# A change to a kernel

A Trainium2 kernel in Tile for eight cores. Each change is traced through the code before it is run; then its result is given, and at the end why.

## The inputs

From the reference program:

~~~python
kernel_name = 'mk_adaln_d1_jaxref_r8_c2e7fd'
_drawn_inputs = setup_float32
def setup_float32(seed: int=0):
    np.random.seed(seed)
    _w = jnp.asarray
    def _L0_attn_setup():
        import jax, jax.numpy as jnp
        import numpy as np
        B, L, C = (2, 512, 128)
        H, WIN = (16, 128)
        D = C // H
        key = jax.random.key(0)
        ks = jax.random.split(key, 9)
        s = 0.02
        return {'x': jax.random.normal(ks[0], (B, L, C), jnp.float32), 'wq': jax.random.normal(ks[1], (C, C), jnp.float32) * s, 'bq': jnp.zeros((C,), jnp.float32), 'wk': jax.random.normal(ks[2], (C, C), jnp.float32) * s, 'bk': jnp.zeros((C,), jnp.float32), 'wv': jax.random.normal(ks[3], (C, C), jnp.float32) * s, 'bv': jnp.zeros((C,), jnp.float32), 'wo': jax.random.normal(ks[4], (C, C), jnp.float32) * s, 'bo': jnp.zeros((C,), jnp.float32)}
    _L0_attn_in = _L0_attn_setup()
    def _L0_ffn_setup():
        import jax, jax.numpy as jnp
        import numpy as np
        W_SCALE = 0.02
        TOP_K = 2
        key = jax.random.key(0)
        ks = jax.random.split(key, 5)
        B, S, H, I, E = (2, 128, 128, 512, 8)
        return {'x': jax.random.normal(ks[0], (B, S, H), dtype=jnp.float32), 'gate': jax.random.normal(ks[1], (H, E), dtype=jnp.float32) * W_SCALE, 'experts_w1': jax.random.normal(ks[2], (E, H, I), dtype=jnp.float32) * W_SCALE, 'experts_w2': jax.random.normal(ks[3], (E, I, H), dtype=jnp.float32) * W_SCALE, 'experts_w3': jax.random.normal(ks[4], (E, H, I), dtype=jnp.float32) * W_SCALE}
    _L0_ffn_in = _L0_ffn_setup()
    _L0_c = _w((lambda *s: np.random.randn(*s).astype(np.float32) * 0.05)(8, 128))
    _L0_wmod = _w((lambda *s: np.random.randn(*s).astype(np.float32) * 0.05)(128, 6 * 128) * 128 ** (-0.5))
    _d = {'L0_attn_x': _L0_attn_in['x'], 'L0_attn_wq': _L0_attn_in['wq'], 'L0_attn_bq': _L0_attn_in['bq'], 'L0_attn_wk': _L0_attn_in['wk'], 'L0_attn_bk': _L0_attn_in['bk'], 'L0_attn_wv': _L0_attn_in['wv'], 'L0_attn_bv': _L0_attn_in['bv'], 'L0_attn_wo': _L0_attn_in['wo'], 'L0_attn_bo': _L0_attn_in['bo'], 'L0_ffn_gate': _L0_ffn_in['gate'], 'L0_ffn_experts_w1': _L0_ffn_in['experts_w1'], 'L0_ffn_experts_w2': _L0_ffn_in['experts_w2'], 'L0_ffn_experts_w3': _L0_ffn_in['experts_w3'], 'L0_c': _L0_c, 'L0_wmod': _L0_wmod}
    _x0 = _d['L0_attn_x']
    _d['L0_attn_x'] = jax.random.normal(jax.random.fold_in(jax.random.key(0), 1), (8, 256, 128), dtype=_x0.dtype)
    del _x0
    return _d
def setup_float32(seed=0):
    import zlib
    import numpy as np
    out = dict(_drawn_inputs(seed))
    spreads = {'L0_attn_bq': (0.0, 0.8),
     'L0_attn_bk': (0.0, 0.8),
     'L0_attn_bv': (0.0, 0.8),
     'L0_attn_bo': (0.0, 0.323)}
    factors = {'L0_attn_wq': 8.0,
     'L0_attn_wk': 8.0,
     'L0_attn_wv': 8.0,
     'L0_attn_wo': 8.0,
     'L0_ffn_gate': 8.0,
     'L0_ffn_experts_w1': 8.0,
     'L0_ffn_experts_w2': 8.0,
     'L0_ffn_experts_w3': 8.0}
    for name, (base, spread) in spreads.items():
        noise = np.random.default_rng([zlib.crc32(name.encode()), seed]).standard_normal(out[name].shape)
        drawn = base * np.exp(spread * noise) if base else spread * noise
        out[name] = jnp.asarray(drawn.astype(out[name].dtype))
    for name, factor in factors.items():
        out[name] = (out[name] * factor).astype(out[name].dtype)
    return out
def setup_inputs():
    return {k: jnp.asarray(v).astype(jnp.bfloat16) for k, v in setup_float32(0).items()}
~~~

## The kernel

This version passes the check below.

~~~python
from contextlib import ExitStack
import ml_dtypes
import numpy as np
import concourse.bass as bass
import concourse.tile as tile
from concourse import mybir
dt = mybir.dt
BF, F32 = dt.bfloat16, dt.float32
AF = mybir.ActivationFunctionType
OP = mybir.AluOpType
ALL = ("core_a", "core_b", "hbm")
def input_shard_spec():
    return {"L0_attn_x": (ALL, None, None), "L0_c": (ALL, None)}
C_ID, C_MJ, C_ON, C_MM, C_N = 0, 128, 132, 260, 516
def _consts():
    t = np.zeros((128, C_N), np.float32)
    i = np.arange(128)
    t[:, C_ID:C_ID + 128] = np.eye(128)
    for j in range(4):
        t[:, C_ON + 32 * j + 8 * j:C_ON + 32 * j + 8 * j + 8] = 1.0
        t[:, C_MJ + j] = (i % 32) // 8 == j
    t[:, C_MM:C_MM + 128] = i[:, None] <= i[None, :]
    t[:, C_MM + 128:C_MM + 256] = i[:, None] >= i[None, :]
    t[64:, C_MM:C_MM + 64] = t[64:, C_MM + 192:C_MM + 256]
    return t.astype(ml_dtypes.bfloat16)
def _counts():
    q = np.arange(256)
    r = np.concatenate([np.zeros(256), np.where(q < 128, 128 - q, q - 127)])
    return r[None].astype(ml_dtypes.bfloat16)
def kernel(tc: tile.TileContext, ins: dict, outs: list) -> None:
    nc = tc.nc
    V, S, G, T = nc.vector, nc.scalar, nc.gpsimd, nc.tensor
    out = outs[0]
    I = {k[3:]: v[:] for k, v in ins.items()}
    cdram = nc.inline_tensor(_consts(), name="ktable")
    ndram = nc.inline_tensor(_counts(), name="kcounts")
    with ExitStack() as st:
        sb = st.enter_context(tc.tile_pool(name="sb", bufs=1))
        pp = st.enter_context(tc.tile_pool(name="pp", bufs=1, space=bass.MemoryType.PSUM))
        def t_(name, shape, d=F32):
            return sb.tile(shape, d, name=name)
        def bank(name, shape):
            return pp.tile(shape, F32, name=name, tag="bank", bufs=7)
        every = [t_("every%d" % t, [128, 8, 128], BF) for t in range(2)]
        cc = st.enter_context(tc.collective(replica_groups=[list(range(8))], shared_outs=[e[:] for e in every], sems=2))
        st.enter_context(tc.manual_schedule())
        col = lambda a: a.rearrange("(k o) -> k o", o=1)
        row = lambda a: a.rearrange("(o k) -> o k", o=1)
        xi = t_("xi", [128, 2, 128], BF)
        nc.sync.dma_start(xi[:], I["attn_x"].rearrange("b (p t) c -> p (b t) c", t=2))
        ccol = t_("ccol", [128, 1], BF)
        nc.sync.dma_start(ccol[:], I["c"].rearrange("o k -> k o"))
        wmod = t_("wmod", [128, 768], BF)
        nc.sync.dma_start(wmod[:], I["wmod"])
        kt = t_("kt", [128, C_N], BF)
        nc.sync.dma_start(kt[:], cdram[:, :])
        wqkv = t_("wqkv", [128, 4, 128], BF)
        for i, n in enumerate(("wk", "wq", "wv")):
            nc.sync.dma_start(wqkv[:, i], I["attn_" + n])
        bcol = t_("bcol", [128, 2], BF)
        for i, n in enumerate(("bk", "bq")):
            nc.sync.dma_start(bcol[:, i:i + 1], col(I["attn_" + n]))
        bvrow = t_("bvrow", [1, 128], BF)
        nc.sync.dma_start(bvrow[:], row(I["attn_bv"]))
        cnt = t_("cnt", [1, 512], BF)
        nc.sync.dma_start(cnt[:], ndram[:, :])
        bocol = t_("bocol", [128, 1], BF)
        nc.sync.dma_start(bocol[:], col(I["attn_bo"]))
        nc.sync.dma_start(wqkv[:, 3], I["attn_wo"])
        xs = t_("xs", [128, 2, 128], BF)
        nc.sync.dma_start(xs[:], I["attn_x"].rearrange("b (t p) c -> p (b t) c", t=2))
        gate = t_("gate", [128, 8], BF)
        nc.sync.dma_start(gate[:], I["ffn_gate"])
        w1 = t_("w1", [128, 8, 512], BF)
        w3 = t_("w3", [128, 8, 512], BF)
        w2 = t_("w2", [128, 8, 4, 128], BF)
        for e in range(0, 8, 4):
            r = slice(e, e + 4)
            nc.sync.dma_start(w2[:, r], I["ffn_experts_w2"][r].rearrange("e (p q) h -> p e q h", q=4))
            nc.sync.dma_start(w1[:, r], I["ffn_experts_w1"][r].rearrange("e h i -> h e i"))
            nc.sync.dma_start(w3[:, r], I["ffn_experts_w3"][r].rearrange("e h i -> h e i"))
        warm = t_("warm", [128, 512], BF)
        V.memset(warm[:], 0.0)
        mhalf = t_("mhalf", [128, 2])
        V.memset(mhalf[:], -0.5)
        onesr = t_("onesr", [1, 256], BF)
        V.memset(onesr[:], 1.0)
        ones32 = t_("ones32", [128, 128])
        G.memset(ones32[:], 1.0)
        vm = t_("vm", [128, 2, 4 * 136], BF)
        G.memset(vm[:], 0.0)
        io = t_("io", [128, 8])
        G.iota(io[:], pattern=[[1, 8]], base=0, channel_multiplier=0, allow_small_or_imprecise_dtypes=True)
        pnd = pp.tile([128, 2, 256], F32, name="pnd", tag="nd", bufs=1)
        def dummy(n, w=256):
            for _ in range(n):
                T.matmul(pnd[:].rearrange("p a q -> p (a q)")[:, 0:w], lhsT=warm[:, 0:128], rhs=warm[:, 0:w], start=True, stop=True)
        dummy(16)
        def stats(srcs, mv):
            s6 = t_("s6", [128, len(srcs), 6])
            for k, src in enumerate(srcs):
                V.bn_stats(s6[:, k], src)
            for k in range(len(srcs)):
                V.bn_aggr(mv[:, k], s6[:, k])
        def rsqrt(mv, n):
            rs = t_("rs", [128, n])
            V.tensor_scalar(out=rs[:], in0=mv[:, 0:n, 1], scalar1=1e-5, scalar2=None, op0=OP.add)
            G.tensor_tensor(out=rs[:], in0=rs[:], in1=mhalf[:, 0:n], op=OP.pow)
            return rs
        def normed(src, mv, k, rs):
            hn = t_("hn", [128, 128])
            V.tensor_scalar(out=hn[:], in0=src, scalar1=mv[:, k, 0:1], scalar2=rs[:, k:k + 1], op0=OP.subtract, op1=OP.mult)
            return hn
        sb_tile = sb.tile
        uid = [0]
        def t_(name, shape, d=F32):
            uid[0] += 1
            return sb_tile(shape, d, name="%s_%d" % (name, uid[0]))
        mv1 = t_("mv1", [128, 2, 2])
        stats([xi[:, t] for t in range(2)], mv1)
        rs1 = rsqrt(mv1, 2)
        th = t_("th", [128, 1])
        S.activation(th[:], ccol[:], AF.Tanh, scale=0.5)
        scf = t_("scf", [128, 1])
        c2 = t_("c2", [128, 1])
        V.tensor_scalar(out=c2[:], in0=ccol[:], scalar1=0.5, scalar2=None, op0=OP.mult)
        V.scalar_tensor_tensor(out=scf[:], in0=th[:], scalar=1.0, in1=c2[:], op0=OP.add, op1=OP.mult)
        sch = t_("sch", [128, 2], BF)
        V.tensor_copy(out=sch[:, 0:1], in_=scf[:])
        V.tensor_tensor(out=sch[:, 1:2], in0=scf[:], in1=sch[:, 0:1], op=OP.subtract)
        pm = bank("pm", [128, 6])
        for i in range(6):
            for s in range(2):
                T.matmul(pm[:, i:i + 1], lhsT=wmod[:, 128 * i:128 * i + 128], rhs=sch[:, s:s + 1], start=s == 0, stop=s == 1)
        hn1 = [normed(xi[:, t], mv1, t, rs1) for t in range(2)]
        mod = t_("mod", [128, 6])
        V.tensor_copy(out=mod[:], in_=pm[:])
        V.tensor_scalar(out=mod[:, 1::3], in0=mod[:, 1::3], scalar1=1.0, scalar2=None, op0=OP.add)
        idf = t_("idf", [128, 128])
        S.copy(idf[:], kt[:, C_ID:C_ID + 128])
        wf = t_("wf", [128, 3, 128])
        for i in range(3):
            S.copy(wf[:, i], wqkv[:, i])
        mj = t_("mj", [128, 4])
        S.mul(mj[:], kt[:, C_MJ:C_MJ + 4], float(1.0 / np.sqrt(8.0)))
        bqk = t_("bqk", [128, 2])
        S.copy(bqk[:], bcol[:])
        hT = t_("hT", [128, 256])
        kT = t_("kT", [128, 256])
        qm = t_("qm", [128, 4, 256])
        pts = [bank("pt", [128, 128]) for t in range(2)]
        for t in range(2):
            T.transpose(pts[t][:], hn1[t][:], idf[:])
        hTv = hT[:].rearrange("c (p t) -> c t p", t=2)
        V.tensor_scalar(out=hTv[:, 0], in0=pts[0][:], scalar1=mod[:, 1:2], scalar2=mod[:, 0:1], op0=OP.mult, op1=OP.add)
        S.activation(hTv[:, 1], pts[1][:], AF.Identity, scale=mod[:, 1:2], bias=mod[:, 0:1])
        dummy(2, 512)
        pqs, pks = [None, None], [None, None]
        def proj_in(i, t):
            p = bank("pi", [128, 128])
            T.matmul(p[:], lhsT=wf[:, i], rhs=hT[:, 128 * t:128 * t + 128], start=True, stop=True)
            (pks, pqs)[i][t] = p
        def kcopy(t):
            S.activation(kT[:, 128 * t:128 * t + 128], pks[t][:], AF.Identity, bias=bqk[:, 0:1])
        def qmask(t, lo, hi):
            n = hi - lo
            V.scalar_tensor_tensor(out=qm[:, :, 128 * t + lo:128 * t + hi],
                                   in0=pqs[t][:, lo:hi].rearrange("c (o q) -> c o q", o=1).to_broadcast([128, 4, n]),
                                   scalar=bqk[:, 1:2], in1=mj[:].rearrange("c (j o) -> c j o", o=1).to_broadcast([128, 4, n]),
                                   op0=OP.add, op1=OP.mult)
        gc = t_("gc", [128, 3])
        sg2 = t_("sg2", [128, 2])
        ga2 = mod[:, 2::3]
        V.tensor_scalar(out=sg2[:], in0=ga2, scalar1=0.0, scalar2=2.0, op0=OP.is_ge, op1=OP.mult)
        V.tensor_scalar(out=sg2[:], in0=sg2[:], scalar1=1.0, scalar2=None, op0=OP.subtract)
        V.tensor_tensor(out=gc[:, 0:2], in0=ga2, in1=sg2[:], op=OP.mult)
        V.scalar_tensor_tensor(out=gc[:, 0:2], in0=gc[:, 0:2], scalar=0.25, in1=sg2[:], op0=OP.max, op1=OP.mult)
        proj_in(0, 0)
        kcopy(0)
        proj_in(1, 0)
        qmask(0, 64, 128)
        proj_in(0, 1)
        kcopy(1)
        proj_in(1, 1)
        dummy(2, 512)
        qmask(0, 0, 64)
        qmask(1, 0, 128)
        V.tensor_tensor(out=gc[:, 2:3], in0=gc[:, 0:1], in1=bocol[:], op=OP.mult)
        dg = t_("dg", [128, 3, 128])
        ex = t_("ex", [128, 4, 4, 2, 4, 64], BF)
        rden = t_("rden", [128, 256])
        aT = t_("aT", [128, 256])
        QR = [slice(64 * w, 64 * w + 64) for w in range(4)]
        def score(w):
            qb = w // 2
            if w == 3:
                tl = [bank("ps", [128, 4, 64]) for _ in range(4)]
                for g in range(4):
                    pr = slice(32 * g, 32 * g + 32)
                    T.matmul(tl[g][:], lhsT=kT[pr, 128:256], rhs=qm[pr, :, QR[3]], start=True, stop=True, skip_group_check=True)
                return tl
            tl = [bank("ps", [128, 2, 4, 64]) for g in range(4)]
            for g in range(4):
                pr = slice(32 * g, 32 * g + 32)
                T.matmul(tl[g][:, 0], lhsT=kT[pr, 128 * qb:128 * qb + 128], rhs=qm[pr, :, QR[w]], start=True, stop=True,
                         skip_group_check=True)
            for g in range(4):
                pr = slice(32 * g, 32 * g + 32)
                if w == 0:
                    T.matmul(tl[g][0:64, 1], lhsT=kT[pr, 128:192], rhs=qm[pr, :, QR[0]], start=True, stop=True, skip_group_check=True,
                             tile_position=(32 * g, 0))
                    T.matmul(tl[g][64:128, 1], lhsT=kT[pr, 64:128], rhs=qm[pr, :, QR[3]], start=True, stop=True, skip_group_check=True,
                             tile_position=(32 * g, 64))
                else:
                    kb = 1 - qb
                    T.matmul(tl[g][:, 1], lhsT=kT[pr, 128 * kb:128 * kb + 128], rhs=qm[pr, :, QR[w]], start=True, stop=True,
                             skip_group_check=True)
            return tl
        def exps(w, tl):
            if w == 3:
                for g in range(4):
                    S.activation(ex[:, 3, g, 0], tl[g][:], AF.Exp)
                return
            for g in range(4):
                S.activation(ex[:, w, g], tl[g][:], AF.Exp)
        def mask(w):
            e = ex[:, w, :, 1]
            V.tensor_tensor(out=e, in0=e, in1=kt[:, C_MM + 64 * w:C_MM + 64 * w + 64].rearrange("p (a b q) -> p a b q", a=1, b=1)
                            .to_broadcast([128, 4, 4, 64]), op=OP.mult)
        def av(qs, sl, kp, kb, qw, stop):
            n = len(qs)
            r = slice(64 * qs[0], 64 * qs[0] + 64 * n)
            for j in range(4):
                for k in range(2):
                    for g in range(4):
                        lh = vm[kp, kb, 128 * j + 32 * g:128 * j + 32 * g + 32] if k == 0 else kt[kp, C_ON + 32 * j:C_ON + 32 * j + 32]
                        T.matmul(pnd[32 * g:32 * g + 32, k, r], lhsT=lh, rhs=ex[kp, qw:qw + n, g, sl, j], start=False,
                                 stop=stop and j == 3, skip_group_check=True, tile_position=(kp.start, 32 * g))
        KA, KL, KH = slice(0, 128), slice(0, 64), slice(64, 128)
        def norm_a(w):
            r = QR[w]
            V.reciprocal(rden[:, r], pnd[:, 1, r])
            V.tensor_tensor(out=aT[:, r], in0=pnd[:, 0, r], in1=rden[:, r], op=OP.mult)
        def value(kb):
            pv = bank("pv", [128, 128])
            T.matmul(pv[:], lhsT=hT[:, 128 * kb:128 * kb + 128], rhs=wf[:, 2], start=True, stop=False)
            T.matmul(pv[:], lhsT=onesr[:, 0:128], rhs=bvrow[:], start=False, stop=True)
            V.tensor_copy(
                out=vm[:, kb].rearrange("p (j x) -> p j x", x=136)[:, :, 0:128].rearrange("p j (g y) -> p j g y", y=32)[:, :, :, 0:8],
                in_=pv[:].rearrange("p (g j d) -> p j g d", g=4, j=4))
        tl1 = score(1)
        exps(1, tl1)
        value(0)
        value(1)
        T.matmul(pnd[:].rearrange("p a q -> p (a q)"), lhsT=onesr[:, 0:128], rhs=cnt[:], start=True, stop=False, skip_group_check=True)
        for i in range(3):
            V.tensor_scalar(out=dg[:, i], in0=idf[:], scalar1=gc[:, i:i + 1], scalar2=None, op0=OP.mult)
        tl0 = score(0)
        exps(0, tl0)
        mask(1)
        av([1], 1, KA, 1, 1, False)
        tl2 = score(2)
        exps(2, tl2)
        pg = bank("pg", [128, 3, 128])
        T.matmul(pg[:].rearrange("p a c -> p (a c)"), lhsT=ones32[:], rhs=dg[:].rearrange("p a c -> p (a c)"), start=True, stop=True)
        gg = t_("gg", [128, 3, 128])
        V.tensor_copy(out=gg[:], in_=pg[:])
        gbb = t_("gbb", [128, 128], BF)
        G.tensor_copy(out=gbb[:], in_=gg[:, 1])
        wog = t_("wog", [128, 128])
        G.tensor_tensor(out=wog[:], in0=wqkv[:, 3], in1=gg[:, 0], op=OP.mult)
        xb = t_("xb", [128, 2, 128])
        G.tensor_tensor(out=xb[:, 0], in0=xs[:, 0], in1=gg[:, 2], op=OP.add)
        G.tensor_tensor(out=xb[:, 1], in0=xs[:, 1], in1=gg[:, 2], op=OP.add)
        gatef = t_("gatef", [128, 8])
        G.tensor_copy(out=gatef[:], in_=gate[:])
        w2g = t_("w2g", [128, 2, 4, 128], BF)
        def scale_w2(e):
            for h in range(2):
                r = slice(2 * h, 2 * h + 2)
                G.tensor_tensor(out=w2g[:, e - 6, r], in0=w2[:, e, r],
                                in1=gbb[:].rearrange("p (o c) -> p o c", o=1).to_broadcast([128, 2, 128]), op=OP.mult)
        h2b = [t_("h2b", [128, 128], BF) for t in range(2)]
        h2f = [t_("h2f", [128, 128]) for t in range(2)]
        x2 = [t_("x2", [128, 128]) for t in range(2)]
        rwt = [t_("rwt", [128, 8]) for t in range(2)]
        def proj(t):
            py = bank("py", [128, 128])
            T.matmul(py[:], lhsT=aT[:, 128 * t:128 * t + 128], rhs=wog[:], start=True, stop=True)
            V.tensor_tensor(out=x2[t][:], in0=py[:], in1=xb[:, t], op=OP.add)
            mv = t_("mv", [128, 1, 2])
            stats([x2[t][:]], mv)
            return mv, rsqrt(mv, 1)
        def norm2(t, mv, rs):
            hn = normed(x2[t][:], mv, 0, rs)
            pt = bank("pt", [128, 128])
            T.transpose(pt[:], hn[:], idf[:])
            if t == 0:
                S.activation(h2b[t][:], pt[:], AF.Identity, scale=mod[:, 4:5], bias=mod[:, 3:4])
            V.tensor_scalar(out=h2f[t][:], in0=pt[:], scalar1=mod[:, 4:5], scalar2=mod[:, 3:4], op0=OP.mult, op1=OP.add)
            if t == 1:
                V.tensor_copy(out=h2b[t][:], in_=h2f[t][:])
        def route_a(t):
            pl = bank("pl", [128, 8])
            lg, mx, mi = t_("lg", [128, 8]), t_("mx", [128, 8]), t_("mi", [128, 8], dt.uint32)
            dm, mif = t_("dm", [128, 1]), t_("mif", [128, 2])
            T.matmul(pl[:], lhsT=h2f[t][:], rhs=gatef[:], start=True, stop=True)
            V.tensor_copy(out=lg[:], in_=pl[:])
            V.max(mx[:], lg[:])
            V.tensor_tensor(out=dm[:], in0=mx[:, 1:2], in1=mx[:, 0:1], op=OP.subtract)
            V.max_index(mi[:], mx[:], lg[:])
            V.tensor_copy(out=mif[:], in_=mi[:, 0:2])
            return dm, mif
        def route_b(t, dm, mif):
            tw, rw = t_("tw", [128, 2]), t_("rw", [128, 8])
            S.activation(dm[:], dm[:], AF.Tanh, scale=0.5)
            V.tensor_scalar(out=tw[:, 0:1], in0=dm[:], scalar1=-0.5, scalar2=0.5, op0=OP.mult, op1=OP.add)
            V.tensor_scalar(out=tw[:, 1:2], in0=dm[:], scalar1=0.5, scalar2=0.5, op0=OP.mult, op1=OP.add)
            V.tensor_scalar(out=rw[:], in0=io[:], scalar1=mif[:, 0:1], scalar2=tw[:, 0:1], op0=OP.is_equal, op1=OP.mult)
            V.tensor_scalar(out=rwt[t][:], in0=io[:], scalar1=mif[:, 1:2], scalar2=tw[:, 1:2], op0=OP.is_equal, op1=OP.mult)
            V.tensor_tensor(out=rwt[t][:], in0=rwt[t][:], in1=rw[:], op=OP.add)
        res = [t_("res", [128, 128], BF) for t in range(2)]
        hid = {}
        def up_pe(t, e):
            ps = [bank("pu", [128, 4, 128]) for _ in range(2)]
            for p, w in zip(ps, (w1, w3)):
                for q in range(4):
                    T.matmul(p[:, q], lhsT=w[:, e].rearrange("h (p q) -> h q p", q=4)[:, q], rhs=h2b[t][:], start=True, stop=True)
            return ps
        def act(t, e, ps):
            sg = sb.tile([128, 4, 128], BF, name="sg", tag="sg", bufs=3)
            h = sb.tile([128, 4, 128], BF, name="hid", tag="hid", bufs=3)
            S.activation(sg[:], ps[0][:], AF.Silu)
            V.tensor_tensor(out=h[:], in0=sg[:], in1=ps[1][:], op=OP.mult)
            hid[t, e] = h
        acc = [t_("acc", [128, 128]) for t in range(2)]
        def down(t, e):
            po = bank("po", [128, 128])
            own = t == 1 and e >= 6
            for q in range(4):
                T.matmul(po[:], lhsT=hid[t, e][:, q], rhs=w2g[:, e - 6, q] if own else w2[:, e, q], start=q == 0, stop=q == 3)
            if own:
                V.scalar_tensor_tensor(out=res[t][:] if e == 7 else x2[t][:], in0=po[:], scalar=rwt[t][:, e:e + 1], in1=x2[t][:], op0=OP.mult, op1=OP.add)
                return
            if e == 0:
                S.activation(acc[t][:], po[:], AF.Copy, scale=rwt[t][:, e:e + 1])
                return
            eo = sb.tile([128, 128], F32, name="eo", tag="eo", bufs=3)
            S.activation(eo[:], po[:], AF.Copy, scale=rwt[t][:, e:e + 1])
            G.tensor_tensor(out=acc[t][:], in0=eo[:], in1=acc[t][:], op=OP.add)
            if e == (7 if t == 0 else 5):
                G.tensor_tensor(out=acc[t][:], in0=acc[t][:], in1=gg[:, 1], op=OP.mult)
                G.tensor_tensor(out=(res if t == 0 else x2)[t][:], in0=acc[t][:], in1=x2[t][:], op=OP.add)
        av([0, 1], 0, KA, 0, 0, False)
        mask(0)
        av([0], 1, KL, 1, 0, True)
        norm_a(1)
        norm_a(0)
        tl3 = score(3)
        exps(3, tl3)
        av([3], 1, KH, 0, 0, False)
        st0 = proj(0)
        tb = t_("tb", [1, 1])
        S.activation(tb[:], ex[0:1, 3, 3, 0, 3, 63:64], AF.Silu)
        mask(2)
        av([2], 1, KA, 0, 2, False)
        av([2, 3], 0, KA, 1, 2, True)
        norm2(0, *st0)
        norm_a(2)
        norm_a(3)
        ups = {0: up_pe(0, 0)}
        r0 = route_a(0)
        ups[1] = up_pe(0, 1)
        act(0, 0, ups[0])
        st1 = proj(1)
        ups[2] = up_pe(0, 2)
        act(0, 1, ups[1])
        route_b(0, *r0)
        down(0, 0)
        act(0, 2, ups[2])
        norm2(1, *st1)
        ups[3] = up_pe(0, 3)
        down(0, 1)
        act(0, 3, ups[3])
        r1 = route_a(1)
        scale_w2(6)
        scale_w2(7)
        seq = [(t, e) for t in range(2) for e in range(8)]
        def send(t):
            inc = cc.remote_dma_broadcast_einops(every[t][:], res[t][:], remote_sem=cc.sems[t], repeat="R p f -> S p R f")
            return inc
        incs = []
        for n in range(4, 16):
            u = up_pe(*seq[n])
            down(*seq[n - 2])
            if seq[n - 2] == (0, 7):
                incs.append(send(0))
            act(*seq[n], u)
            if n == 5:
                route_b(1, *r1)
        down(*seq[14])
        down(*seq[15])
        incs.append(send(1))
        for t in range(2):
            cc.wait_inc(cc.sems[t], incs[t], acquire=[every[t][:]])
            nc.sync.dma_start(out[:, 128 * t:128 * t + 128].rearrange("b p h -> p b h"), every[t][:])
~~~

## The check

Each version is built for the chip and then run in the instruction-level simulator with its race detector on. The run must end, and the outputs must be finite and agree with the reference within bounds. A version can fail by a data race, a semaphore race, a deadlock, NaN or inf, wrong values, a read of memory that it has not written, or a refusal by the build. The simulator fills memory that was never written with NaN and refuses most reads of bytes that still belong to an earlier tile. Tile gives a tile its slot at its first write; tiles of one tag take their slots in the order in which the code first writes them, while other ready work may be reordered; a deadlock over slots is found when the kernel is built.

## Change 1, to the kernel above

~~~diff
--- before.py
+++ after.py
@@ -96,6 +96,9 @@
             for _ in range(n):
                 T.matmul(pnd[:].rearrange("p a q -> p (a q)")[:, 0:w], lhsT=warm[:, 0:128], rhs=warm[:, 0:w], start=True, stop=True)
         dummy(16)
+        def warm_up(n, dst, w=128):
+            for _ in range(n):
+                T.matmul(dst, lhsT=warm[:, 0:128], rhs=warm[:, 0:w], start=True, stop=True, skip_group_check=True)
         def stats(srcs, mv):
             s6 = t_("s6", [128, len(srcs), 6])
             for k, src in enumerate(srcs):
@@ -237,17 +240,17 @@
                         T.matmul(pnd[32 * g:32 * g + 32, k, r], lhsT=lh, rhs=ex[kp, qw:qw + n, g, sl, j], start=False,
                                  stop=stop and j == 3, skip_group_check=True, tile_position=(kp.start, 32 * g))
         KA, KL, KH = slice(0, 128), slice(0, 64), slice(64, 128)
-        def norm_a(w):
-            r = QR[w]
+        def norm_a(t):
+            r = slice(128 * t, 128 * t + 128)
             V.reciprocal(rden[:, r], pnd[:, 1, r])
             V.tensor_tensor(out=aT[:, r], in0=pnd[:, 0, r], in1=rden[:, r], op=OP.mult)
         def value(kb):
-            pv = bank("pv", [128, 128])
-            T.matmul(pv[:], lhsT=hT[:, 128 * kb:128 * kb + 128], rhs=wf[:, 2], start=True, stop=False)
-            T.matmul(pv[:], lhsT=onesr[:, 0:128], rhs=bvrow[:], start=False, stop=True)
+            pv = pnd[:].rearrange("p a q -> p (a q)")[:, 128 * kb:128 * kb + 128]
+            T.matmul(pv, lhsT=hT[:, 128 * kb:128 * kb + 128], rhs=wf[:, 2], start=True, stop=False)
+            T.matmul(pv, lhsT=onesr[:, 0:128], rhs=bvrow[:], start=False, stop=True)
             V.tensor_copy(
                 out=vm[:, kb].rearrange("p (j x) -> p j x", x=136)[:, :, 0:128].rearrange("p j (g y) -> p j g y", y=32)[:, :, :, 0:8],
-                in_=pv[:].rearrange("p (g j d) -> p j g d", g=4, j=4))
+                in_=pv.rearrange("p (g j d) -> p j g d", g=4, j=4))
         tl1 = score(1)
         exps(1, tl1)
         value(0)
@@ -258,11 +261,17 @@
         tl0 = score(0)
         exps(0, tl0)
         mask(1)
-        av([1], 1, KA, 1, 1, False)
         tl2 = score(2)
         exps(2, tl2)
+        av([1], 1, KA, 1, 1, False)
         pg = bank("pg", [128, 3, 128])
         T.matmul(pg[:].rearrange("p a c -> p (a c)"), lhsT=ones32[:], rhs=dg[:].rearrange("p a c -> p (a c)"), start=True, stop=True)
+        av([0, 1], 0, KA, 0, 0, False)
+        mask(0)
+        av([0], 1, KL, 1, 0, True)
+        tl3 = score(3)
+        exps(3, tl3)
+        av([3], 1, KH, 0, 0, False)
         gg = t_("gg", [128, 3, 128])
         V.tensor_copy(out=gg[:], in_=pg[:])
         gbb = t_("gbb", [128, 128], BF)
@@ -286,6 +295,8 @@
         rwt = [t_("rwt", [128, 8]) for t in range(2)]
         def proj(t):
             py = bank("py", [128, 128])
+            if t == 0:
+                warm_up(6, py[:])
             T.matmul(py[:], lhsT=aT[:, 128 * t:128 * t + 128], rhs=wog[:], start=True, stop=True)
             V.tensor_tensor(out=x2[t][:], in0=py[:], in1=xb[:, t], op=OP.add)
             mv = t_("mv", [128, 1, 2])
@@ -294,6 +305,8 @@
         def norm2(t, mv, rs):
             hn = normed(x2[t][:], mv, 0, rs)
             pt = bank("pt", [128, 128])
+            if t == 0:
+                warm_up(6, pt[:])
             T.transpose(pt[:], hn[:], idf[:])
             if t == 0:
                 S.activation(h2b[t][:], pt[:], AF.Identity, scale=mod[:, 4:5], bias=mod[:, 3:4])
@@ -327,12 +340,17 @@
                 for q in range(4):
                     T.matmul(p[:, q], lhsT=w[:, e].rearrange("h (p q) -> h q p", q=4)[:, q], rhs=h2b[t][:], start=True, stop=True)
             return ps
+        sgs = {}
+        def silu(t, e, ps):
+            sgs[t, e] = sb.tile([128, 4, 128], BF, name="sg", tag="sg", bufs=3)
+            S.activation(sgs[t, e][:], ps[0][:], AF.Silu)
+        def mult(t, e, ps):
+            h = sb.tile([128, 4, 128], BF, name="hid", tag="hid", bufs=3)
+            V.tensor_tensor(out=h[:], in0=sgs[t, e][:], in1=ps[1][:], op=OP.mult)
+            hid[t, e] = h
         def act(t, e, ps):
-            sg = sb.tile([128, 4, 128], BF, name="sg", tag="sg", bufs=3)
-            h = sb.tile([128, 4, 128], BF, name="hid", tag="hid", bufs=3)
-            S.activation(sg[:], ps[0][:], AF.Silu)
-            V.tensor_tensor(out=h[:], in0=sg[:], in1=ps[1][:], op=OP.mult)
-            hid[t, e] = h
+            silu(t, e, ps)
+            mult(t, e, ps)
         acc = [t_("acc", [128, 128]) for t in range(2)]
         def down(t, e):
             po = bank("po", [128, 128])
@@ -351,14 +369,7 @@
             if e == (7 if t == 0 else 5):
                 G.tensor_tensor(out=acc[t][:], in0=acc[t][:], in1=gg[:, 1], op=OP.mult)
                 G.tensor_tensor(out=(res if t == 0 else x2)[t][:], in0=acc[t][:], in1=x2[t][:], op=OP.add)
-        av([0, 1], 0, KA, 0, 0, False)
-        mask(0)
-        av([0], 1, KL, 1, 0, True)
-        norm_a(1)
         norm_a(0)
-        tl3 = score(3)
-        exps(3, tl3)
-        av([3], 1, KH, 0, 0, False)
         st0 = proj(0)
         tb = t_("tb", [1, 1])
         S.activation(tb[:], ex[0:1, 3, 3, 0, 3, 63:64], AF.Silu)
@@ -366,23 +377,25 @@
         av([2], 1, KA, 0, 2, False)
         av([2, 3], 0, KA, 1, 2, True)
         norm2(0, *st0)
-        norm_a(2)
-        norm_a(3)
+        norm_a(1)
         ups = {0: up_pe(0, 0)}
         r0 = route_a(0)
         ups[1] = up_pe(0, 1)
-        act(0, 0, ups[0])
+        silu(0, 0, ups[0])
+        mult(0, 0, ups[0])
+        route_b(0, *r0)
+        silu(0, 1, ups[1])
+        mult(0, 1, ups[1])
         st1 = proj(1)
         ups[2] = up_pe(0, 2)
-        act(0, 1, ups[1])
-        route_b(0, *r0)
         down(0, 0)
-        act(0, 2, ups[2])
+        silu(0, 2, ups[2])
+        ups[3] = up_pe(0, 3)
+        mult(0, 2, ups[2])
         norm2(1, *st1)
-        ups[3] = up_pe(0, 3)
         down(0, 1)
-        act(0, 3, ups[3])
-        r1 = route_a(1)
+        silu(0, 3, ups[3])
+        mult(0, 3, ups[3])
         scale_w2(6)
         scale_w2(7)
         seq = [(t, e) for t in range(2) for e in range(8)]
@@ -396,6 +409,8 @@
             if seq[n - 2] == (0, 7):
                 incs.append(send(0))
             act(*seq[n], u)
+            if n == 4:
+                r1 = route_a(1)
             if n == 5:
                 route_b(1, *r1)
         down(*seq[14])
~~~

### Trace

**1. Hunks in order.**
- `warm_up(n, dst, w=128)` is defined. It issues matmuls of the zeroed `warm` into `dst`.
- `norm_a` now takes a 128-column half of `pnd`, `rden` and `aT`.
- `value` writes `pnd` columns 128*kb to 128*kb+128 and no longer takes a `bank` tile.
- `av([1],…)` moves behind `score(2)`. `av([0,1])`, `mask(0)`, `av([0])`, `score(3)`, `exps(3)` and `av([3])` move up to just after the `pg` matmul.
- `proj(0)` and `norm2(0)` get six warm-up matmuls each, into `py` and `pt`.
- `act` is split into `silu` and `mult`, with a new dict `sgs`. Tags `sg` and `hid` keep three slots.
- The tail is reordered: `norm_a(0)`/`norm_a(1)`, an earlier `route_b(0)`, `ups[3]` before `mult(0, 2)`, and `route_a(1)` inside the loop at n == 4.

**2. Does `value` in `pnd` damage the accumulator?** `pnd` is [128,2,256] fp32, 2048 bytes, one bank. `value(0)` writes columns 0..127 with `start=True`, adds the bias with `start=False`, and is copied to `vm`. `value(1)` then does columns 128..255; its `start=True` clears the written bits of the whole bank, but group 0 is already complete and its data stays. Next comes `T.matmul(pnd[:]…, rhs=cnt[:], start=True, stop=False, …)` over all 512 columns. It overwrites every element with 0 (numerator) or the count (denominator). No `av` runs before that line, so no value residue survives in the sums.

**3. Is the reuse ordered against VectorE?** The copy out of columns 0..127 and the `value(1)` matmul share a bank. The pairs TensorE write/VectorE read lie on the one tile `pnd`, and Tile tracks them per bank and serialises two engines. The cnt matmul likewise waits for the second copy. No instruction those copies need comes later on TensorE. The `pv` slices are views of `pnd`, and their rearrangement matches the old [128,128] shape.

**4. `av` coverage with `norm_a(t)`.** Before `norm_a(0)`, which reads columns 0..127, the calls are: `av([1],1,KA,1,1)` for 64..127, `av([0,1],0,KA,0,0)` for 0..127, and `av([0],1,KL,1,0)` for 0..63. That is every contribution to queries 0..127. Before `norm_a(1)`: `av([3],1,KH,0,0)` for 192..255, `av([2],1,KA,0,2)` for 128..191, and `av([2,3],0,KA,1,2)` for 128..255. All are written earlier. `rden` and `aT` receive 128 columns each time, so `proj(0)` and `proj(1)` read written bytes.

**5. Are the `ex` operands ready?** `av([0,1],0)` reads `ex[:, 0:2, g, 0]`, from `exps(0)` and `exps(1)`. `av([0])` and `av([3])` read `ex[…, 0, g, 1]`, which `mask(0)` multiplies just above them. `mask(1)` precedes `av([1])`, and `mask(2)` precedes `av([2])`. `ex[:, 3, g, 0]` comes from `exps(3)` before `av([2, 3], …)`.

**6. Do the row tiles KL and KH collide in `pnd`?** Formerly `norm_a` reads of `pnd` stood between `av([0],…KL…)` (rows 0..63) and `av([3],…KH…)` (rows 64..127), and forced a wait. That wait is gone. The Trainium skill (PSUM) says two TensorE writes from different row tiles into one bank and quadrant at once can collide. Between them stands `score(3)`: four matmuls with `pr = slice(32 * g, 32 * g + 32)` and 256 columns each. Those with g = 2 and 3 occupy rows 64..127, so KH must follow them on those rows. The Trainium skill's TensorE page has matmuls start and finish in program order. The last KL matmul streams only 64 columns, and the `score(3)` matmuls on rows 64..127 finish after it. KH therefore starts once KL is finished. The columns 0..63 and 192..255 are disjoint too. This remains the thinnest margin, but no overlap follows from the lines.

**7. Bank slots through attention (seven).** First writes in order: pm 1, pt 2-3, pi 4-7, tl1 8-11, tl0 12-15, tl2 16-19, pg 20, tl3 21-24, py 25, pt 26. Taken in rotation, tl0 needs 5-8, freed by `qmask`, `kcopy` and the first exp of tl1. tl2 needs 9-12, freed by exps. tl3 needs 14-17, freed by `exps(0)` and `exps(2)`. None waits for `pg` at 20, whose reader `V.tensor_copy(out=gg[:], …)` now stands after `score(3)`. That copy sits behind `mask(0)` on VectorE, which waits only for `exps(0)`. No cycle forms.

**8. Warm-ups.** `warm_up(6, py[:])` writes [128,128] with zero products, after `warm` is set by `V.memset(warm[:], 0.0)`. The real projection has `start=True` and overwrites. For `pt`, `T.transpose(pt[:], hn[:], idf[:])` follows; even an accumulate would add to exact zeros. The tiles are first written by the warm-ups in the same tag order, and slots 18 and 19 were freed by `exps(2)`.

**9. Tail slots.** Continue numbering: u0 27-28, pl 29, u1 30-31, py1 32, u2 33-34, po0 35, u3 36-37, pt1 38, po1 39. u2 waits for 26 and 27, freed by `norm2(0)` and `silu(0, 0)`. u3 waits for 29 (the `lg` copy) and 30 (`silu(0, 1)`), not for u2, so putting it before `mult(0, 2)` is harmless. pt1 waits for 31, read by `mult(0, 1)`. At n = 4, u4 is 40-41, po2 42 and pl1 43, waiting for 33-36; their readers, through `silu(0, 3)`, are already issued. A middle trip takes three banks and reuses those of over two trips earlier. At n = 15, u waits for banks whose `act` and `down` are issued.

**10. Engine cycles.** ScalarE: silu 0, tanh of `route_b(0)`, silu 1, scale of `down(0,0)`, silu 2. The tanh needs `dm`, issued on VectorE in `route_a(0)` before `mult(0, 0)`. VectorE then runs the rest of `route_b`, `mult(0, 1)`, `x2[1]`, `mult(0, 2)`, and the normalisation of `norm2(1)`. TensorE: u2, down 0, u3, transpose 1, down 1. Each consumer's producer is earlier in every queue. `hid` slot 0 is reused by `mult(0, 3)` after `down(0, 0)`; `sg` slot 0 by `silu(0, 3)` after `mult(0, 0)`.

**11. Moved reads.** `rwt[0]` is written by `route_b(0)` before `down(0, 0)`. `r1` is assigned at n = 4 and used at n = 5; `h2f[1]` was written by `norm2(1)` before the loop. `rwt[1]` is first read in `down(1, 0)` at n = 10. The semaphore and broadcast lines are unchanged.

**12. Weighing.** No fault was established. The riskiest new access is KH after KL in one bank without the VectorE wait; the `score(3)` matmuls on rows 64..127 and in-order matmul completion close it. The `value` reuse of `pnd` is closed by the cnt matmul with `start=True`. The forecast is a pass.

Verdict before the run: it passes the check (chance of passing: 85 in 100).

### Result

The version failed with a data race.

~~~text
concourse.bass_interp.WorkerRaceCondition: Worker process crashed during simulation: 1 (exit code 1), 2 (exit code 1), 3 (exit code 1), 4 (exit code 1), 5 (exit code 1), 6 (exit code 1), 7 (exit code 1), 8 (exit code 1)
Worker 1 raised bass_rust.PsumBankConflict: PSUM bank conflict (core 0): PE WRITE(pnd_154) and the earlier PE WRITE(pnd_154) both use PSUM bank 0, partitions 0-31, and nothing orders them: the earlier instruction is PE instruction #293 and engine PE is only synchronized with PE instructions through #104. PSUM collision: two Tensor Engine matmuls from different row tiles (stationary operands at SBUF partitions 0 and 64, tiling mode 64x32) write the same PSUM bank quadrant (partitions 0-31 and 0-31) without ordering. The PE array runs different row tiles of one tiling mode concurrently; on trn2  [cut]
Prior Instruction I-414 :  PE Matmult out=[dt.float32@pnd_154_set+256:[[512, 32], [1, 64]]] in=[dt.bfloat16@ex_21_253_set+448:[[8192, 64], [1, 64]], dt.bfloat16@kt_113_set+228:[[516, 64], [1, 32]]] start_tensor_calc=False stop_tensor_calc=True tile_size=(64, 32) tile_position=(0, 0) ldweights=False  layer=timed_kernel
Current Instruction I-430 :  PE Matmult out=[dt.float32@pnd_154_set+192:[[512, 32], [1, 64]]] in=[dt.bfloat16@ex_21_253_set+524544:[[8192, 64], [1, 64]], dt.bfloat16@vm_150_set+69632:[[1088, 64], [1, 32]]] start_tensor_calc=False stop_tensor_calc=False tile_size=(64, 32) tile_position=(64, 0) ldweights=False  layer=timed_kernel
Prior Instruction Traceback:
File "kernel.py", line 271, in kernel
av([0], 1, KL, 1, 0, True)
File "kernel.py", line 240, in av
T.matmul(pnd[32 * g:32 * g + 32, k, r], lhsT=lh, rhs=ex[kp, qw:qw + n, g, sl, j], start=False,
~~~

## Trying a fix

The message, cut after "on trn2", names two PE writes of `pnd` on partitions 0-31. I-414, PE #293, is `av([0], 1, KL, 1, 0, True)`: `kt` +228 is 132+96, so j=3, g=0, into columns 0-63 of k=1 (+256). I-430 starts at partition 64 (`vm` +69632 is 64*1088): the first matmul of `av([3], 1, KH, 0, 0, False)`, columns 192-255 of k=0. PE is synchronized with itself only through #104. The change moved KH above `norm_a(0)`, whose `pnd` reads separated the two. Step 6 relied on `score(3)` and queue order, which do not order different row tiles; disjoint columns still share the bank. KL must complete before KH is issued. Placing KH after `proj(0)`, which waits for `norm_a(0)`, supplies that and leaves the warm-ups ahead of the wait.

~~~diff
--- before.py
+++ after.py
@@ -272,5 +272,4 @@
         tl3 = score(3)
         exps(3, tl3)
-        av([3], 1, KH, 0, 0, False)
         gg = t_("gg", [128, 3, 128])
         V.tensor_copy(out=gg[:], in_=pg[:])
@@ -372,4 +371,5 @@
         norm_a(0)
         st0 = proj(0)
+        av([3], 1, KH, 0, 0, False)
         tb = t_("tb", [1, 1])
         S.activation(tb[:], ex[0:1, 3, 3, 0, 3, 63:64], AF.Silu)
~~~

VectorE reads `pnd` in `norm_a(0)` after the last KL matmul, and TensorE needs that result in `aT` before KH, so the two row tiles are ordered. KH still precedes `norm_a(1)` and has its masked `ex`. No bank tile changes its order, and VectorE needs nothing from KH before `norm_a(1)`. The other `pnd` sums use all 128 rows. The remaining risk is a second fault in the new tail or in `value`, hidden by the early stop. Chance of passing: 89 in 100.

The patched version passed the check.

The pass confirms that the check accepts the KL and KH calls with `proj(0)` between them; the patched version was not run on a chip. The patch cures the fault and gives up issuing KH ahead of `proj(0)`. Directly behind `norm_a(0)` would also do. "The other `pnd` sums use all 128 rows" is false: the `cnt` matmul and the bias matmuls in `value`, with `lhsT=onesr[:, 0:128]`, use one row; the other `av` calls use 128.

## Why change 1 failed

The rule is in the Trainium skill's PSUM page: different row tiles of one tiling mode may not write one bank quadrant at once, and software must order them. The collision goes by bank and quadrant, not by column.

In the passing kernel `norm_a(1)` and `norm_a(0)` stood between the calls: VectorE read `pnd` after KL, and the next TensorE write of `pnd` waited for those reads.

The page reports error 1004 on trn2 for unordered row tiles, but whether this pair overlaps on a chip, behind `score(3)`, is unclear and not run.

The trace in hindsight. Step 6 went wrong. It named the exact pair, saw that the `norm_a` wait was gone, and then closed the suspicion with `score(3)`: "KH therefore starts once KL is finished." That turns issue order, in-order completion and the row occupancy of `score(3)` into a synchronisation. The PSUM page it cited leaves the ordering of different row tiles to software, and the check accepts no in-order completion here, although the TensorE page reports that matmuls end in program order. The same page has matmuls of different row tiles run concurrently, so the order of their ends does not keep their writes apart.

The printed code showed it: between the KL and KH calls stand only `tl3 = score(3)` and `exps(3, tl3)`, neither of which reads `pnd`. `score(3)` may wait for bank slots, but those waits concern the exps that read `tl0` and `tl2`, not the KL matmuls. Step 12 repeated the false closure. The slot numbers of steps 7 and 9 recount correctly.

To carry over. When matmuls of different row tiles of one tiling mode (`KL` and `KH`) write the same bank quadrant, and above all when a change removes or moves another engine's access to that bank from between them, look for a cross-engine wait or an explicit drain between them that covers the earlier row tile's matmuls; intervening matmuls in other banks and disjoint columns do not count.
